# A change to a kernel

A Trainium2 kernel in raw Bass. Each change is traced through the code before it is run; then its result is given, and at the end why.

## The inputs

From the reference program:

~~~python
kernel_name = 'mk_gnn_ffn_d2_gnn_r16_1f936d'
~~~

The reference program's inputs, by name, type and shape:

~~~text
x: float32 [625, 512]
src: int32 [20000]
dst: int32 [20000]
L0_gnn_W_conv: float32 [512, 128]
L0_gnn_b_conv: float32 [128]
L0_gnn_W_lin: float32 [128, 512]
L0_gnn_b_lin: float32 [512]
L0_ffn_Wa: float32 [3, 160, 160]
L0_ffn_ba: float32 [3, 160]
L0_ffn_Ws: float32 [3, 160, 160]
L0_ffn_bs: float32 [3, 160]
L1_gnn_W: float32 [3, 512, 512]
L1_gnn_b: float32 [3, 512]
L1_ffn_Wr: float32 [15, 512]
L1_ffn_br: float32 [15]
L1_ffn_W1: float32 [16, 512, 2048]
L1_ffn_b1: float32 [16, 2048]
L1_ffn_W2: float32 [16, 2048, 512]
L1_ffn_b2: float32 [16, 512]
~~~

## The kernel

This version passes the check below. Parts that the changes do not touch are left out, as marked.

~~~python
from contextlib import ExitStack
import numpy as np
import concourse.bass as bass
from concourse import mybir
F32 = mybir.dt.float32
BF16 = mybir.dt.bfloat16
F16 = mybir.dt.float16
I32 = mybir.dt.int32
U32 = mybir.dt.uint32
ALU = mybir.AluOpType
ACT = mybir.ActivationFunctionType
AX = mybir.AxisListType
N_NODES, DIM, N_EDGES = 625, 512, 20000
NCH = 5
NC = N_NODES // NCH
KD = DIM // 128
HALF = (N_NODES + 1) // 2
NPAD = 2 * HALF
HALVES = ((0, HALF), (HALF, N_NODES))
EPS = 1e-5
RING = 4
GROUP = RING * NC
EG = N_EDGES // GROUP
# ... lines 24 to 28 left out
GM, GT = 128, GE - 128
CASES = 4
# ... lines 31 to 33 left out
NE, HID = 16, 2048
MH = HID // 128
SA, SB_ = 64, 32
ROWS = SA + SB_
FIXED = 2
MORE = (N_NODES - 1) // SA
# ... lines 40 to 46 stand in the diff
        ctx.enter_context(nc.allow_non_contiguous_dma(reason="small bias columns"))
        def sb(name, shape, dt=F32):
            return ctx.enter_context(nc.sbuf_tensor(name, shape, dt))
        def sem(name):
            return ctx.enter_context(nc.semaphore(name))
        w1_sb = [sb(f"w1_{b}", [128, KD, HID]) for b in range(2)]
        w2_sb = [sb(f"w2_{b}", [128, MH, DIM]) for b in range(2)]
        xs = sb("xs", [128, NCH, DIM])
        xn = sb("xn", [128, NCH, DIM])
        XT = sb("XT", [128, 4 * NPAD])
        H = sb("H", [128, NCH * DIM])
        FB = sb("FB", [128, 4 * NPAD])
        C = sb("C", [128, NCH, NPAD])
        G = sb("G", [128, KD * DIM])
        ident = sb("ident", [128, 128])
# ... lines 62 to 67 left out
        iota = sb("iota", [128, NPAD], F16)
# ... lines 69 to 81 left out
        small = sb("small", [128, 760])
        ranges = sb("ranges", [1, 3, NCH], I32)
        npairs_t = sb("npairs_t", [1, 1], I32)
        home = small[:, 728:744]
        thr = small[:, 640:656]
# ... lines 87 to 92 stand in the diff
        assert RING * (SW + DW) // 2 <= 1512
        loops = G[:, 0:NCH * NC].bitcast(BF16)
        ident16 = loops[0:NC, GROUP:GROUP + NC]
        wconv = H[:, 1880:1880 + DIM].rearrange("p (k n) -> p k n", k=KD)
# ... lines 97 to 122 left out
        fold = FB[:, DIM:DIM + 16]
        lgT = FB[:, 640:640 + N_NODES]
        wr_nat = XT[0:15, 1280:1280 + DIM]
        h_sb = H[:, 0:3 * DIM].rearrange("p (t n) -> p t n", t=3)
        xT = [H[:, 1536 + b * KD * SA:1536 + (b + 1) * KD * SA].rearrange("p (k s) -> p k s", k=KD) for b in range(2)]
# ... lines 128 to 145 stand in the diff
            names = " ".join(f"d{i}" for i in range(len(dims)))
            if len(dims) > 1:
                v = v.rearrange(f"p ({names}) -> p {names}", **{f"d{i}": d for i, d in enumerate(dims)})
            return v
        leaf = sv(150, NCH, NE)
        keys = sv(716, NCH)
        oh16 = small[:, 230:230 + NCH * NE // 2].bitcast(BF16).rearrange("p (c e) -> p c e", e=NE)
        s_edges, s_x, s_wconv, s_blin, s_cols = (sem(n) for n in ("edges_in", "x_in", "wconv_in", "blin_in", "cols_in"))
        s_wlin, s_ffnw, s_win, s_gw, s_bg2 = (sem(n) for n in ("wlin_in", "ffnw_in", "win_in", "gnnw_in", "bg2_in"))
        s_w1 = [sem(f"w1_in{b}") for b in range(2)]
        s_w2 = [[sem(f"w2_in{b}_{q}") for q in range(4)] for b in range(2)]
        s_iota, s_ident, s_rev, s_ones, s_loops, s_winz = (sem(n) for n in
            ("iota_ready", "ident_ready", "rev_ready", "ones_ready", "loops_ready", "win_cleared"))
        s_pool = sem("pool_chain")
        s_wz = sem("ffn_weights_cleared")
        s_dve = sem("dve_chain")
        s_var, s_std, s_ln = sem("var_ready"), sem("std_ready"), sem("layernorm_ready")
        s_tp, s_tpc = sem("transposed"), sem("transposed_copied")
        s_h0, s_h0c = sem("h0_ready"), sem("h0_copied")
        s_onehot, s_used = sem("onehot_ready"), sem("onehot_used")
        s_er, s_mm, s_ecol, s_mmrow, s_range = (sem(n) for n in ("edge_floats", "group_min_max", "edge_columns", "min_max_rows", "ranges_ready"))
        s_near, s_dhot, s_go = sem("square_distances"), sem("target_onehot_ready"), sem("group_start")
        s_blk, s_h0s = sem("block_counted"), sem("h0_scaled")
        s_sq, s_disc, s_ct, s_turned, s_A = (sem(n) for n in
            ("sqrt_degree_ready", "inverse_ready", "block_scaled", "block_turned", "adjacency_ready"))
        s_agg0, s_agg0c, s_lin, s_x1 = sem("agg0_ready"), sem("agg0_copied"), sem("lin_ready"), sem("x1_ready")
# ... lines 172 to 178 stand in the diff
        s_lg, s_oh, s_rank, s_table = (sem(n) for n in ("logits", "onehot16", "ranks", "table_ready"))
# ... lines 180 to 193 stand in the diff
        def rows16(n):
            return ((0, n // 16 * 16), (n // 16 * 16, n))
        n_ffnw = [0]
        @block.sync
        def _(sp):
            for i, e in enumerate((src, dst)):
                sp.dma_start(ei[:, i, :], e.rearrange("(g e) -> g e", e=GROUP)).then_inc(s_edges, 16)
            xv = x.rearrange("(c p) d -> p c d", p=NC)
            for a, b in rows16(NC):
                sp.dma_start(xs[a:b, :, :], xv[a:b]).then_inc(s_x, 16)
            sp.dma_start(wconv, Wconv.rearrange("(k p) n -> p k n", p=128)).then_inc(s_wconv, 16)
            sp.wait_ge(s_wz, 1)
            sp.dma_start(bconv_c[:, :], bconv.rearrange("(p a) -> p a", a=1)).then_inc(s_cols, 16)
            for l in range(2):
                sp.dma_start(bg_c[:, l, :], bg[l, :].rearrange("(k p) -> p k", p=128)).then_inc(s_cols, 16)
            sp.dma_start(br_b[0:NC, :], br.rearrange("(a n) -> a n", a=1).to_broadcast([NC, 15])).then_inc(s_cols, 16)
# ... lines 210 to 228 left out
            sp.wait_ge(s_winz, 1)
            for q, (w, b) in enumerate(((Wa, ba), (Ws, bs))):
                for s in range(2):
                    for f0, i0 in ((0, 0), (2, 35)):
                        for f in range(2):
                            r = 2 * (f0 + f) + s
                            sp.dma_start(win[r:r + 1, 2 * q + s, :], w[0, :, i0 + f:i0 + f + 1].rearrange("o a -> a o")).then_inc(s_win, 16)
                    sp.dma_start(win[8 + s:9 + s, 2 * q + s, :], b[0:1, :]).then_inc(s_win, 16)
            for b in range(2):
                for k in range(KD):
                    sp.dma_start(w1_sb[b][:, k, :], W1[b, k * 128:(k + 1) * 128, :]).then_inc(s_w1[b], 16)
                for q in range(4):
                    sp.dma_start(w2_sb[b][:, 4 * q:4 * q + 4, :],
                                 W2[b, q * DIM:(q + 1) * DIM, :].rearrange("(p m) n -> p m n", p=128)).then_inc(s_w2[b][q], 16)
            sp.wait_ge(s_blk, NCH)
            sp.dma_start(blin_b[0:NC, :], blin.rearrange("(a n) -> a n", a=1).to_broadcast([NC, DIM])).then_inc(s_blin, 16)
            sp.wait_ge(s_h0, 2)
            sp.dma_start(wlin, Wlin).then_inc(s_wlin, 16)
            sp.wait_ge(s_y3, 3)
            for l in range(3):
                if l:
                    sp.wait_ge(s_gh, NCH * l)
                sp.dma_start(Gw, Wg[l].rearrange("(k p) n -> p k n", p=128)).then_inc(s_gw, 16)
                if l == 0:
# ... lines 253 to 259 stand in the diff
                for b in range(2):
                    done = 2 * p + b + 1
                    e = sp.value_load(tab[0:1, bass.ds(done + 1, 1)], min_val=0, max_val=NE - 1)
                    for k in range(KD):
                        if k < KD - 1:
                            sp.wait_ge(s_w1u, (done - 1) * (KD - 1) + k + 1)
                        else:
                            sp.wait_ge(s_h, done * 2)
                        sp.dma_start(w1_sb[b][:, k, :], W1[bass.ds(e, 1), k * 128:(k + 1) * 128, :].rearrange("a p n -> (a p) n")).then_inc(s_w1[b], 16)
                    for q in range(4):
# ... lines 270 to 280 stand in the diff
            def link(ins):
                n[0] += 1
                ins.then_inc(s_pool, 1)
                pool.wait_ge(s_pool, n[0])
            nc.gpsimd.iota(iota_i[:, :], pattern=[[1, NPAD]], base=0, channel_multiplier=0).then_inc(s_iota, 1)
            nc.gpsimd.iota(part_i, pattern=[[0, 1]], base=0, channel_multiplier=1)
            nc.gpsimd.iota(rev_i, pattern=[[0, NCH * 4], [-1, 16]], base=16, channel_multiplier=0).then_inc(s_rev, 1)
# ... lines 288 to 297 left out
            nc.gpsimd.memset(S[:, :, NPAD:SW], 1.0).then_inc(s_ones, 1)
            link(nc.gpsimd.memset(loops[:, :], 0.0))
            nc.gpsimd.affine_select(out=ident16, in_=ident16, compare_op=ALU.not_equal, fill=1.0, base=0,
                                    pattern=[[-1, NC]], channel_multiplier=1).then_inc(s_loops, 1)
            nc.gpsimd.memset(G[:, 1024:1024 + 4 * GE], 0.0).then_inc(s_winz, 1)
            pool.wait_ge(s_blk, NCH)
# ... lines 304 to 309 stand in the diff
            def sqrt_var(batches=ALL_CHUNKS):
                for first, end in batches:
                    batch_no[0] += 1
                    act.wait_ge(s_var, batch_no[0])
                    nc.scalar.activation(rstd[0:NC, first:end], rstd[0:NC, first:end], ACT.Sqrt).then_inc(s_std, 1)
            tp_no = [0]
            def copy_chunk(c, bank):
                tp_no[0] += 1
                act.wait_ge(s_tp, tp_no[0])
                nc.scalar.activation(XTn[:, :, c * NC:(c + 1) * NC], P[:, bank, 0:KD * NC].rearrange("p (k n) -> p k n", k=KD),
                                     ACT.Copy).then_inc(s_tpc, 1)
# ... lines 321 to 326 left out
            def target_onehots(t):
# ... lines 328 to 331 left out
                with act.Fori(0, length) as u:
                    act.wait_ge(s_dhot, (base + u) * ACT_D + ACT_D)
                    act.sem_inc(s_go, 1)
# ... lines 335 to 402 left out
            nc.scalar.activation(lgT[:, 0:4 * NC], P[:, 7, 0:4 * NC], ACT.Copy).then_inc(s_lgc, 1)
            copy_chunk(4, 6)
            nc.scalar.activation(rstd[0:1, 0:1], ones[0:1, 0:1], ACT.Gelu)
            act.sem_inc(s_ycp, 1)
            act.wait_ge(s_table, 1)
            last = act.value_load(npairs_t[0:1, 0:1], min_val=NE // 2 - 1, max_val=MAX_PAIRS - 1)
            def tile_out(p, b, end=False):
                i = 2 * p + b
                more = end and b == 0
                act.wait_ge(s_bTc, i + 1)
# ... lines 413 to 419 left out
                if more:
                    act.wait_ge(s_hTB, 1)
                    for m in range(MH):
                        c = 4 * (m % 4) + m // 4
# ... lines 424 to 435 stand in the diff
            for b in range(2):
                tile_out(last, b, end=True)
        @block.tensor
        def _(pe):
# ... lines 440 to 444 left out
            for i in range(2):
                for j in range(RING):
                    at = (i * RING + j) * EG
# ... lines 448 to 450 left out
            for i in range(2):
                mm = nc.tensor.matmul(P[0:1, 7, i * EG:(i + 1) * EG], stats[0:EG, 0, i:i + 1], ident[0:EG, 0:EG], start=True, stop=True)
            mm.then_inc(s_mmrow, 1)
# ... lines 454 to 488 left out
            def conv_chunk(c, bank, at):
                pe.wait_ge(s_tpc, c + 1)
                for k in range(KD):
                    mm = nc.tensor.matmul(P[0:NC, bank, at:at + 128], XTn[:, k, c * NC:(c + 1) * NC],
# ... lines 493 to 498 left out
            for k in range(5):
                bank, at = (6, k * 128) if k < 4 else (7, 128)
# ... lines 501 to 529 left out
            for c in range(NCH):
                for i, (a, b) in enumerate(HALVES):
                    mm = nc.tensor.matmul(P[:, 2 + i, 0:b - a], h0[0:NC, c, :], C[0:NC, c, a:b], start=(c == 0), stop=(c == NCH - 1))
# ... lines 533 to 548 left out
            for g in range(4 * NT):
# ... lines 550 to 557 left out
                if layer == 0:
                    w = win[:, t, 0:GM] if t < CASES else win_tail.rearrange("p c n -> p (c n)")
                    mm = nc.tensor.matmul(bank, w, fT[:, a:b], start=True, stop=True)
                elif t < CASES:
                    tail = slice(t * GT, (t + 1) * GT)
                    nc.tensor.matmul(bank, wmid[:, t // 2, :], ffn_features(0, t)[:, a:b], start=True, stop=False)
                    mm = nc.tensor.matmul(bank, wmid[tail, 2, :], ffn_features(0, CASES)[tail, a:b], start=False, stop=True)
                else:
                    nc.tensor.matmul(bank, wmid[:, 4, :], ffn_features(0, CASES)[:, a:b], start=True, stop=False, skip_group_check=True)
                    for c in range(CASES):
                        mm = nc.tensor.matmul(P[c * GT:(c + 1) * GT, g % 8, 0:b - a], wmid[:, 3, c * GT:(c + 1) * GT],
                                              ffn_features(0, c)[:, a:b], start=False, stop=True, skip_group_check=True)
                mm.then_inc(s_fm, 1)
            for h, (a, b) in enumerate(HALVES):
# ... lines 572 to 574 left out
                for t in range(NT):
                    mm = nc.tensor.matmul(P[0:2 * CASES, 4 + h, 0:b - a], w3_T[:, t, :], ffn_features(1, t)[:, a:b],
# ... lines 577 to 586 left out
            def gnn_h(l, first=False):
                pe.wait_ge(s_gw, 16 * (l + 1))
                for c in range(NCH):
                    if first:
                        pe.wait_ge(s_tpc, NCH + c + 1)
                    for k in range(KD):
                        if not first and c == 0 and k in (0, KD - 1):
                            pe.wait_ge(s_gac, l * (2 * KD) - (2 if k == 0 else 0))
                        mm = nc.tensor.matmul(P[0:NC, c, :], XTn[:, k, c * NC:(c + 1) * NC], Gw[:, k, :], start=(k == 0), stop=(k == KD - 1))
                    mm.then_inc(s_gh, 1)
            gnn_h(0, first=True)
            with pe.Fori(0, 2) as l:
                for g in range(2 * KD):
                    m, (a, b) = g // 2, HALVES[g % 2]
                    for c in range(NCH):
                        if g == 0:
                            pe.wait_ge(s_ghc, l * NCH + c + 1)
                        mm = nc.tensor.matmul(P[:, (5 + g) % 8, 0:b - a], Hn[0:NC, c, m * 128:(m + 1) * 128], C[0:NC, c, a:b],
# ... lines 605 to 607 left out
            for t in range(NCH):
                for c in range(NCH):
                    if t == 0:
                        pe.wait_ge(s_ghc, 2 * NCH + c + 1)
                    mm = nc.tensor.matmul(P[0:NC, (5 + t) % 8, :], C[0:NC, c, t * NC:(t + 1) * NC], Hn[0:NC, c, :],
                                          start=(c == 0), stop=(c == NCH - 1))
                mm.then_inc(s_ga, 1)
            def logits(bank, a, b):
                for k in range(KD):
                    mm = nc.tensor.matmul(P[32 * k:32 * (k + 1), bank, 0:b - a], wr_T[:, k, :], XTn[:, k, a:b], start=True, stop=True)
# ... lines 618 to 620 left out
            for c in range(4):
                pe.wait_ge(s_ln, 3 * NCH + c + 1)
# ... lines 623 to 625 left out
            pe.wait_ge(s_ln, 4 * NCH)
# ... lines 627 to 639 left out
            for j in range(NCH):
                mm = nc.tensor.matmul(P[:, 6, (j + 1) * NE:(NCH + 1) * NE], ones16[0:NC, :],
                                      oh16[0:NC, j:j + 1, :].to_broadcast([NC, NCH - j, NE]), start=False, stop=(j == NCH - 1), skip_group_check=True)
            mm.then_inc(s_rank, 1)
            pe.wait_ge(s_b1, 16)
# ... lines 645 to 684 stand in the diff
                w1b = w1_sb[b][:, :, :].rearrange("p k (q n) -> p k q n", q=4)
                def first_a(h, k):
                    for g in range(2):
                        mm = nc.tensor.matmul(P[g * SA:(g + 1) * SA, h, :], xT[b][:, k, :], w1a[:, k, h, g],
                                              start=(k == 0), stop=(k == KD - 1))
                    if k == KD - 1:
                        mm.then_inc(s_h, 1)
                    elif h == 1:
                        mm.then_inc(s_w1u, 1)
                def first_b(k):
                    for g in range(4):
                        mm = nc.tensor.matmul(P[g * SB_:(g + 1) * SB_, 2, :], xTB[:, k, :], w1b[:, k, g],
                                              start=(k == 0), stop=(k == KD - 1))
                    if k == KD - 1:
                        mm.then_inc(s_hB, 1)
                def turn(to, h):
                    for j in range(4):
                        t = nc.tensor.transpose(P[:, to, j * 128:(j + 1) * 128], h_sb[:, h, j * 128:(j + 1) * 128], ident[:, :])
                    return t
                for k in range(KD):
# ... lines 705 to 711 stand in the diff
                        first_b(k)
# ... lines 713 to 732 stand in the diff
                            mm = nc.tensor.matmul(P[g * SA:(g + 1) * SA, 7, 0:256], hT[:, m, :], w2_sb[b][:, m, g * 256:(g + 1) * 256],
# ... lines 734 to 763 stand in the diff
                    mm.then_inc(s_l2B, 1)
# ... lines 765 to 785 stand in the diff
            def link(ins):
                n[0] += 1
                ins.then_inc(s_dve, 1)
                dve.wait_ge(s_dve, n[0])
            tt, ts, stt = nc.vector.tensor_tensor, nc.vector.tensor_scalar, nc.vector.scalar_tensor_tensor
            dve.wait_ge(s_edges, 32)
            link(nc.vector.tensor_copy(er, ei))
            dve.sem_inc(s_er, 1)
            nc.vector.tensor_reduce(stats[0:EG, 0, 0:1], er[:, 1, :], AX.X, ALU.min)
            nc.vector.tensor_reduce(stats[0:EG, 0, 1:2], er[:, 1, :], AX.X, ALU.max).then_inc(s_mm, 1)
# ... lines 796 to 804 left out
            first = iota[0:1, 0:NCH * NC].rearrange("p (t n) -> p t n", n=NC)[:, :, 0:1].to_broadcast([1, NCH, EG])
# ... lines 806 to 821 left out
            link(ts(cnt, cnt, 1.0, None, ALU.max))
            dve.wait_ge(s_ones, 3)
            link(nc.vector.tensor_tensor_scan(cum5, ones[0:1, 0:NCH], cnt, 0.0, ALU.mult, ALU.add))
            nc.vector.tensor_copy(ranges[0:1, 0, :], lo)
# ... lines 826 to 835 stand in the diff
                lo_g = dve.value_load(ranges[0:1, 0, t:t + 1], min_val=0, max_val=EG - 1)
                length = dve.value_load(ranges[0:1, 1, t:t + 1], min_val=1, max_val=EG)
                base = dve.value_load(ranges[0:1, 2, t:t + 1], min_val=0, max_val=NCH * EG)
                even = t * NC - t % 2
                with dve.Fori(0, length) as u:
# ... lines 841 to 850 left out
            def norm(chunk_ready=None, batches=ALL_CHUNKS):
                for first, end in batches:
                    for c in range(first, end):
                        if chunk_ready:
                            chunk_ready(c)
                        last = nc.vector.bn_stats(stats[0:NC, c, :], xs[0:NC, c, :])
                    link(last)
                    for c in range(first, end):
                        last = nc.vector.bn_aggr(mv[0:NC, c, :], stats[0:NC, c, :])
# ... lines 860 to 881 left out
            for c in range(NCH):
                last = tt(xs[0:NC, c, :], xs[0:NC, c, :], blin_b[0:NC, :], ALU.add)
# ... lines 884 to 919 left out
            ts(y3T[:, 0:HALF], P[0:2 * CASES, 4, 0:HALF], b3_c[:, 0:1], None, ALU.add).then_inc(s_y3c, 1)
# ... lines 921 to 935 left out
            tt(xs[0:NC, :, 128:160], xs[0:NC, :, 128:160], oh[0:NC].rearrange("p (c s) n -> p c (s n)", s=2), ALU.add)
            link(tt(xs[0:NC, :, 160:161], xs[0:NC, :, 160:161], car[0:NC, :].unsqueeze(2), ALU.add))
            norm()
            with dve.Fori(0, 3) as l:
                for c in range(NCH):
# ... lines 941 to 946 stand in the diff
                link(tt(xn[0:NC, c, :], P[0:NC, (5 + c) % 8, :], bg2_b[0:NC, :], ALU.add))
                stt(xs[0:NC, c, :], xn[0:NC, c, :], 0.0, xs[0:NC, c, :], ALU.max, ALU.add).then_inc(s_x3, 1)
                dve.wait_ge(s_x3, c + 1)
            norm(x3_chunk, LAST_CHUNKS)
            dve.wait_ge(s_lgT, 2)
            nc.vector.tensor_copy(lgT[:, 4 * NC:N_NODES], P[:, 0, 0:NC]).then_inc(s_lgc, 1)
# ... lines 953 to 959 left out
            for d in range(4):
# ... lines 961 to 963 left out
                if d == 0:
                    nc.vector.tensor_copy(right[:, :, :, 1], here)
                    link(ts(right[:, :, :, 0], here, -1.0, 1.0, ALU.mult, ALU.add))
                else:
# ... lines 968 to 973 stand in the diff
            cmpo = sv(518, TAB + 2 - NE, NE)
            more, last2, tmp = small[:, 744:750], small[:, 750:751], small[:, 752:756]
            ts(thr[:, :], iota[:, 0:16], float(SA), None, ALU.mult)
            dve.wait_ge(s_rank, 1)
# ... lines 978 to 998 left out
            tt(sel[0:NC], iota[0:NC, 0:SA].unsqueeze(1).to_broadcast([NC, NCH, SA]),
               le[0:NC, :].unsqueeze(2).to_broadcast([NC, NCH, SA]), ALU.is_equal).then_inc(s_sel, 1)
# ... lines 1001 to 1005 left out
            nc.vector.tensor_copy(eid[:, 0:NE], iota[:, 0:NE])
            link(nc.vector.tensor_reduce(tmp[:, 0:1], top[:, :], AX.X, ALU.add))
            link(tt(cmpo[:], cnt16[:, :].unsqueeze(1).to_broadcast([128, TAB + 2 - NE, NE]),
                    iota[:, 0:TAB + 2 - NE].unsqueeze(2).to_broadcast([128, TAB + 2 - NE, NE]), ALU.is_le))
# ... lines 1010 to 1016 stand in the diff
            link(nc.vector.tensor_reduce(tmp[:, 1:2], row, AX.X, ALU.add))
            link(tt(one, one, at2, ALU.subtract))
            tt(tmp[:, 2:3], tmp[:, 1:2], tmp[:, 0:1], ALU.subtract)
            link(tt(tmp[:, 3:4], last2, tmp[:, 0:1], ALU.subtract))
            link(stt(pos, one, tmp[:, 3:4], iota[:, 0:TAB + 2], ALU.mult, ALU.add))
            link(stt(eidf, one, tmp[:, 2:3], eid, ALU.mult, ALU.add))
            nc.vector.tensor_copy(tab[0:1, :], eidf[0:1, :]).then_inc(s_table, 1)
            link(ts(row, pos, float(NE), float(SB_), ALU.min, ALU.mult))
# ... lines 1025 to 1053 stand in the diff
                for t in range(2):
# ... lines 1055 to 1092 stand in the diff
def kernel(**inputs):
    import numpy as _np
    import concourse.bacc as _bacc
    from concourse import mybir as _mybir
# ... lines 1097 to 1107 left out
~~~

## The check

Each version is built for the chip and then run in the instruction-level simulator with its race detector on. The run must end, and the outputs must be finite and agree with the reference within bounds. A version can fail by a data race, a semaphore race, a deadlock, NaN or inf, wrong values, a read of memory that it has not written, or a refusal by the build. The simulator fills memory that was never written with NaN and refuses most reads of bytes that still belong to an earlier tile.

## Change 1, to the kernel above

~~~diff
--- before.py
+++ after.py
@@ -40,7 +40,7 @@
 MAX_PAIRS = NE // 2 + -(-MORE // 2)
 TAB = 2 * MAX_PAIRS
 ROUND = 12582912.0
-FREE_BANKS = ((0, 1), (2, 5), (3, 4), (6, 7))
+EMPTY = 8192.0
 def build(nc, x, src, dst, Wconv, bconv, Wlin, blin, Wa, ba, Ws, bs, Wg, bg, Wr, br, W1, b1, W2, b2, out):
     ctx = ExitStack()
     with ctx:
@@ -87,6 +87,7 @@
         tab = small[0:1, 684:684 + TAB + 2].bitcast(I32)
         offs = small[:, 518:518 + (TAB + 2) * NCH].rearrange("p (t c) -> p t c", c=NCH)
         P = ctx.enter_context(nc.psum_tensor("P", [128, 8, 512], F32))
+        x_dram = nc.dram_tensor("normed_rows", [N_NODES, DIM], F32, kind="Internal").ap()
         sqd = H[:, 1512:1512 + ACT_D * DW // 2].bitcast(BF16).rearrange("p (r n) -> p r n", r=ACT_D)
         S = H[:, 0:RING * SW // 2].bitcast(BF16).rearrange("p (r n) -> p r n", r=RING)
         D = H[:, RING * SW // 2:RING * (SW + DW) // 2].bitcast(BF16).rearrange("p (r n) -> p r n", r=RING)
@@ -128,18 +129,27 @@
         xTB = H[:, 2048:2048 + KD * SB_].rearrange("p (k s) -> p k s", k=KD)
         hT = FB[:, 0:MH * SA].rearrange("p (m s) -> p m s", m=MH)
         hTB = FB[:, MH * SA:MH * ROWS].rearrange("p (m s) -> p m s", m=MH)
-        y_sb = XT[:, 1024:1280]
-        y_sbB = XT[:, 1280:1280 + DIM]
+        y_sb = [XT[:, 1024 + b * 256:1280 + b * 256] for b in range(2)]
+        y_sbB = XT[:, 384:512]
         sel = XT[:, 1792:1792 + NCH * SA].rearrange("p (c s) -> p c s", c=NCH)
-        selB = XT[:, 0:NCH * SB_].rearrange("p (c s) -> p c s", c=NCH)
+        x_row = XT[:, 0:256]
+        x_rowB = XT[:, 256:384]
+        in_tile = C[:, :, :].rearrange("p c n -> p (c n)")[:, 0:(TAB + 2) * NCH].rearrange("p (t c) -> p t c", c=NCH)
+        tok_tile = C[:, :, :].rearrange("p c n -> p (c n)")[:, 160:160 + (TAB + 2) * NCH].rearrange("p (t c) -> p t c", c=NCH)
+        slots = C[:, :, :].rearrange("p c n -> p (c n)")[:, 320:320 + NCH * SA].rearrange("p (c s) -> p c s", c=NCH)
+        slotsB = C[:, :, :].rearrange("p c n -> p (c n)")[:, 640:640 + NCH * SB_].rearrange("p (c s) -> p c s", c=NCH)
+        rows_f = C[:, :, :].rearrange("p c n -> p (c n)")[:, 800:800 + 2 * (TAB + 2)].rearrange("p (a t) -> p a t", a=2)
+        rows_i = C[:, :, :].rearrange("p c n -> p (c n)")[:, 860:860 + 2 * (TAB + 2)].bitcast(I32).rearrange("p (a t) -> p a t", a=2)
+        row_in, row_out = (C[:, :, :].rearrange("p c n -> p (c n)")[:, 920 + i:921 + i].bitcast(I32) for i in range(2))
+        row_inB, row_outB = (C[:, :, :].rearrange("p c n -> p (c n)")[:, 922 + i:923 + i].bitcast(I32) for i in range(2))
+        spos = C[:, :, :].rearrange("p c n -> p (c n)")[:, 930:930 + NCH]
         b1_nat = G[0:4 * NE, 0:DIM]
-        b1T = G[:, 512:768]
-        bT = [G[:, 768 + b * MH:768 + (b + 1) * MH] for b in range(2)]
-        b2_sb = G[0:NE, 1024:1024 + DIM]
-        bsel = G[0:NE, 1536:1536 + SA]
-        maps = C[:, :, :].rearrange("p c n -> p (c n)")
-        key_row, slot_of, slot_ofB = (maps[:, i * NPAD:i * NPAD + N_NODES] for i in range(3))
-        part, part64, part32, part_t = (small[:, 756 + i:757 + i] for i in range(4))
+        b1T = G[:, 512:512 + NE * (MH + 1)].rearrange("p (e m) -> p e m", e=NE)
+        b1T_flat = G[:, 512:512 + NE * (MH + 1)]
+        bT = [G[:, 800 + b * (MH + 1):800 + (b + 1) * (MH + 1)] for b in range(2)]
+        b2_rows = G[:, 1024:1024 + DIM]
+        part, half_of, quarter_of, part_t = (small[:, 756 + i:757 + i] for i in range(4))
+        token = small[:, 721:721 + NCH]
         def sv(at, *dims):
             n = int(np.prod(dims))
             v = small[:, at:at + n]
@@ -172,7 +182,7 @@
         s_feat, s_fT, s_fTc, s_wmid, s_wmidc = (sem(n) for n in ("feat_ready", "featT", "featT_copied", "wmid_T", "wmid_copied"))
         s_fm, s_fd, s_fa, s_y3 = sem("ffn_mm"), sem("ffn_dve_copied"), sem("ffn_act_copied"), sem("ffn_out_ready")
         s_fTz = sem("inputs_cleared")
-        s_sel, s_selB = sem("tile_selector_ready"), sem("more_selector_ready")
+        s_sel = sem("tile0_selector_ready")
         s_y3c, s_wint = sem("ffn_out_copied"), sem("win_tail_copied")
         s_xsum = sem("x1_plus_norm")
         s_gh, s_ghc, s_ga, s_gac, s_x3 = (sem(n) for n in ("gnn_h", "gnn_h_copied", "gnn_agg", "gnn_agg_copied", "x3_ready"))
@@ -180,14 +190,17 @@
         s_wrz, s_fold, s_lgT, s_lgc = (sem(n) for n in ("router_cleared", "fold_ready", "logits_by_feature", "logits_copied"))
         s_b2, s_b1, s_b1T, s_b1Tc = (sem(n) for n in
             ("b2_in", "b1_in", "b1_transposed", "b1_copied"))
-        s_krow, s_slot, s_bsel, s_comb, s_add = (sem(n) for n in
-            ("key_rows", "slot_map_ready", "bias_selector_ready", "rows_combined", "rows_added"))
+        s_b2z, s_xst, s_ost, s_slots, s_rows, s_idx = (sem(n) for n in
+            ("b2_cleared", "normed_stored", "x3_stored", "slots_ready", "slot_rows", "row_numbers"))
+        s_xr, s_xrB, s_rowB = sem("tile_rows_in"), sem("more_rows_in"), sem("more_cleared")
+        s_yst, s_ystB = [sem(f"tile_out_stored{b}") for b in range(2)], sem("more_out_stored")
+        s_ycpB, s_rin = sem("more_out_copied"), sem("row_numbers_picked")
+        s_xrow, s_xrowc = sem("tile0_rows"), sem("tile0_rows_copied")
         s_xT, s_xTc = sem("tile_transposed"), sem("tile_copied")
         s_h, s_hc, s_hT, s_gelu, s_l2 = (sem(n) for n in ("hidden_bank", "hidden_copied", "hidden_transposed", "gelu_done", "expert_out"))
         s_bTc, s_ycp, s_w1u = sem("tile_bias_copied"), sem("y_copied"), sem("w1_rows_used")
         s_xTB, s_xTBc, s_hB, s_hBc, s_hTB, s_geluB, s_l2B = (sem(n) for n in ("more_transposed",
             "more_copied", "more_hidden", "more_hidden_copied", "more_hidden_transposed", "more_gelu", "more_out"))
-        s_fin, s_out = sem("final_ready"), sem("out_stored")
         block = ctx.enter_context(nc.Block())
         ALL_CHUNKS = ((0, NCH),)
         LAST_CHUNKS = ((0, 3), (3, 4), (4, 5))
@@ -253,7 +266,15 @@
                     sp.dma_start(bg2_b[0:NC, :], bg[2:3, :].to_broadcast([NC, DIM])).then_inc(s_bg2, 16)
             sp.wait_ge(s_gh, NCH * 3)
             sp.dma_start(b1_nat, b1.rearrange("e (q n) -> (e q) n", q=4)).then_inc(s_b1, 16)
-            sp.dma_start(b2_sb, b2).then_inc(s_b2, 16)
+            sp.wait_ge(s_b2z, 1)
+            sp.dma_start(b2_rows[0:NE, :], b2).then_inc(s_b2, 16)
+            for c in range(NCH):
+                sp.wait_ge(s_x3, c + 1)
+                for a, b in rows16(NC):
+                    sp.dma_start(out[c * NC + a:c * NC + b, :], xs[a:b, c, :]).then_inc(s_ost, 16)
+                sp.wait_ge(s_ln, 3 * NCH + c + 1)
+                for a, b in rows16(NC):
+                    sp.dma_start(x_dram[c * NC + a:c * NC + b, :], xn[a:b, c, :]).then_inc(s_xst, 16)
             sp.wait_ge(s_table, 1)
             last = sp.value_load(npairs_t[0:1, 0:1], min_val=NE // 2 - 1, max_val=MAX_PAIRS - 1)
             with sp.Fori(0, last) as p:
@@ -270,11 +291,6 @@
                         sp.wait_ge(s_l2, 4 * (done - 1) + q + 1)
                         sp.dma_start(w2_sb[b][:, 4 * q:4 * q + 4, :],
                                      W2[bass.ds(e, 1), q * DIM:(q + 1) * DIM, :].rearrange("a (p m) n -> p (a m) n", p=128)).then_inc(s_w2[b][q], 16)
-            for c in range(NCH):
-                sp.wait_ge(s_fin, c + 1)
-                for i, (a, b) in enumerate(rows16(NC)):
-                    sp.dma_start(out[c * NC + a:c * NC + b, :], xs[a:b, c, :]).then_inc(s_out, 16)
-            sp.wait_ge(s_out, 16 * 2 * NCH)
         @block.gpsimd
         def _(pool):
             n = [0]
@@ -304,6 +320,54 @@
             nc.gpsimd.memset(fT, 0.0).then_inc(s_fTz, 1)
             pool.wait_ge(s_fTc, 1)
             nc.gpsimd.tensor_tensor(xs[0:NC, :, :], xs[0:NC, :, :], xn[0:NC, :, :], ALU.add).then_inc(s_xsum, 1)
+            pool.wait_ge(s_gh, NCH * 3)
+            nc.gpsimd.memset(b2_rows, 0.0).then_inc(s_b2z, 1)
+            pool.sem_inc(s_yst[0], 16)
+            pool.sem_inc(s_yst[1], 16)
+            pool.wait_ge(s_xst, 16 * 2 * NCH)
+            pool.wait_ge(s_table, 1)
+            last = pool.value_load(npairs_t[0:1, 0:1], min_val=NE // 2 - 1, max_val=MAX_PAIRS - 1)
+            pool.wait_ge(s_idx, 2)
+            def pick(to, which, i, count):
+                nc.gpsimd.tensor_copy(to, rows_i[:, which, bass.ds(i, 1)]).then_inc(s_rin, 1)
+                pool.wait_ge(s_rin, count)
+            def gather(i, count):
+                pick(row_in, 0, i, count)
+                nc.gpsimd.indirect_dma_start(out=x_row, out_offset=None, in_=x_dram.rearrange("t (g n) -> (t g) n", g=2),
+                                             in_offset=bass.IndirectOffsetOnAxis(ap=row_in, axis=0),
+                                             bounds_check=2 * N_NODES - 1, oob_is_err=False).then_inc(s_xr, 16)
+            def scatter(i, b, count):
+                pick(row_out, 0, i, count)
+                nc.gpsimd.indirect_dma_start(out=out.rearrange("t (g n) -> (t g) n", g=2),
+                                             out_offset=bass.IndirectOffsetOnAxis(ap=row_out, axis=0), in_=y_sb[b], in_offset=None,
+                                             bounds_check=2 * N_NODES - 1, oob_is_err=False, compute_op=ALU.add).then_inc(s_yst[b], 16)
+            pool.wait_ge(s_xT, 1)
+            gather(1, 1)
+            pick(row_inB, 1, 2 * last, 2)
+            pool.wait_ge(s_rowB, 1)
+            nc.gpsimd.indirect_dma_start(out=x_rowB, out_offset=None, in_=x_dram.rearrange("t (g n) -> (t g) n", g=4),
+                                         in_offset=bass.IndirectOffsetOnAxis(ap=row_inB, axis=0),
+                                         bounds_check=4 * N_NODES - 1, oob_is_err=False).then_inc(s_xrB, 16)
+            pool.wait_ge(s_ost, 16 * 2 * NCH)
+            with pool.Fori(0, last) as p:
+                for b in range(2):
+                    i = 2 * p + b
+                    pool.wait_ge(s_xT, i + 2)
+                    gather(i + 2, 2 * i + 3)
+                    pool.wait_ge(s_ycp, i + 2)
+                    scatter(i, b, 2 * i + 4)
+            pool.wait_ge(s_ycp, 2 * last + 2)
+            scatter(2 * last, 0, 4 * last + 3)
+            pick(row_outB, 1, 2 * last, 4 * last + 4)
+            pool.wait_ge(s_ycpB, 1)
+            nc.gpsimd.indirect_dma_start(out=out.rearrange("t (g n) -> (t g) n", g=4),
+                                         out_offset=bass.IndirectOffsetOnAxis(ap=row_outB, axis=0), in_=y_sbB, in_offset=None,
+                                         bounds_check=4 * N_NODES - 1, oob_is_err=False, compute_op=ALU.add).then_inc(s_ystB, 16)
+            pool.wait_ge(s_ycp, 2 * last + 3)
+            scatter(2 * last + 1, 1, 4 * last + 5)
+            for b in range(2):
+                pool.wait_ge(s_yst[b], 16 * last + 32)
+            pool.wait_ge(s_ystB, 16)
         @block.scalar
         def _(act):
             batch_no = [0]
@@ -424,12 +488,12 @@
                         g = nc.scalar.activation(hTB[:, m, :], P[:, 0, c * SB_:(c + 1) * SB_], ACT.Gelu, bias=bT[b][:, m:m + 1])
                         if m % 4 == 3:
                             g.then_inc(s_geluB, 1)
+                act.wait_ge(s_yst[b], 16 * p + 16)
                 act.wait_ge(s_l2, 4 * i + 4)
+                nc.scalar.activation(y_sb[b], P[:, 7, 0:256], ACT.Copy).then_inc(s_ycp, 1)
                 if more:
                     act.wait_ge(s_l2B, 1)
-                    for g in range(4):
-                        nc.scalar.activation(y_sbB[g * SB_:(g + 1) * SB_, g * 128:(g + 1) * 128], P[g * SB_:(g + 1) * SB_, 5, 0:128], ACT.Copy)
-                nc.scalar.activation(y_sb, P[:, 7, 0:256], ACT.Copy).then_inc(s_ycp, 1)
+                    nc.scalar.activation(y_sbB, P[:, 5, 0:128], ACT.Copy).then_inc(s_ycpB, 1)
             with act.Fori(0, last) as p:
                 for b in range(2):
                     tile_out(p, b)
@@ -645,40 +709,31 @@
             for r in range(4):
                 t = nc.tensor.transpose(P[:, 5, r * 4 * NE:(r + 1) * 4 * NE], b1_nat.rearrange("p (n r) -> p r n", r=4)[:, r, :], ident[0:4 * NE, 0:4 * NE])
             t.then_inc(s_b1T, 1)
-            def select(i):
-                pe.wait_ge(s_sel, i + 1)
-                for k in range(KD):
-                    for c in range(NCH):
-                        mm = nc.tensor.matmul(P[:, 6, k * SA:(k + 1) * SA], xn[0:NC, c, k * 128:(k + 1) * 128], sel[0:NC, c, :],
-                                              start=(c == 0), stop=(c == NCH - 1))
-                mm.then_inc(s_xT, 1)
+            def turn_rows(i):
+                for j in range(2):
+                    t = nc.tensor.transpose(P[:, 6, 256 + j * 128:256 + (j + 1) * 128], x_row[:, j * 128:(j + 1) * 128], ident[:, :])
+                t.then_inc(s_xT, 1)
             keep_warm(4, xn[0:NC, 0, :], bank=4)
-            select(0)
+            pe.wait_ge(s_sel, 1)
             for c in range(NCH):
-                mm = nc.tensor.matmul(P[:, 2 + 2 * (c // 4), (c % 4) * NC:(c % 4 + 1) * NC], keys[0:NC, c:c + 1].to_broadcast([NC, 128]),
-                                      ident[0:NC, 0:NC], start=True, stop=True)
-            mm.then_inc(s_krow, 1)
-            pe.wait_ge(s_b2, 16)
+                for g in range(2):
+                    mm = nc.tensor.matmul(P[g * SA:(g + 1) * SA, 6, 0:256], sel[0:NC, c, :], xn[0:NC, c, g * 256:(g + 1) * 256],
+                                          start=(c == 0), stop=(c == NCH - 1))
+            mm.then_inc(s_xrow, 1)
+            pe.wait_ge(s_xrowc, 1)
+            turn_rows(0)
+            pe.wait_ge(s_slots, 1)
+            for which, n, at in ((0, SA, slots), (1, SB_, slotsB)):
+                for c in range(NCH):
+                    for g in range(128 // n):
+                        mm = nc.tensor.matmul(P[g * n:(g + 1) * n, 7, which * 32:which * 32 + TAB + 2], at[0:NC, c, :],
+                                              tok_tile[0:NC, :, c], start=(c == 0), stop=(c == NCH - 1), skip_group_check=True)
+            mm.then_inc(s_rows, 1)
             pe.wait_ge(s_table, 1)
             last = pe.value_load(npairs_t[0:1, 0:1], min_val=NE // 2 - 1, max_val=MAX_PAIRS - 1)
-            def combine(c, banks, more=False):
-                for g in range(2):
-                    mm = nc.tensor.matmul(P[0:NC, banks[g], 0:256], slot_of[g * SA:(g + 1) * SA, c * NC:(c + 1) * NC],
-                                          y_sb[g * SA:(g + 1) * SA, :], start=True, stop=not more, skip_group_check=more)
-                if more:
-                    for g in range(2):
-                        mm = nc.tensor.matmul(P[0:NC, banks[g], 0:256], slot_ofB[:, c * NC:(c + 1) * NC],
-                                              y_sbB[:, g * 256:(g + 1) * 256], start=False, stop=True, skip_group_check=True)
-                mm.then_inc(s_comb, 1)
             def tile(p, b, end=False):
                 i = 2 * p + b
                 more = end and b == 0
-                def combine_last(c):
-                    if c == 0:
-                        pe.wait_ge(s_slot, i + 1)
-                        pe.wait_ge(s_ycp, i + 1)
-                    pe.wait_ge(s_add, 5 * i + c + 1)
-                    combine(c, (2, 5), more=end and b == 1)
                 pe.wait_ge(s_xTc, i + 1)
                 pe.wait_ge(s_w1[b], 16 * KD * (p + 1))
                 w1a = w1_sb[b][:, :, :].rearrange("p k (h g n) -> p k h g n", h=2, g=2)
@@ -705,7 +760,6 @@
                     first_a(0, k)
                 if more:
                     pe.wait_ge(s_xTBc, 1)
-                    pe.wait_ge(s_add, 5 * i + 1)
                 for k in range(KD):
                     first_a(1, k)
                     if more:
@@ -713,20 +767,18 @@
                     if k == 0:
                         pe.wait_ge(s_hc, 2 * i + 1)
                         turn(3, 0).then_inc(s_hT, 1)
-                if not more:
-                    combine_last(0)
+                pe.wait_ge(s_bTc, i + 1)
+                pe.wait_ge(s_ycp, i + 1)
+                for g in range(2):
+                    nc.tensor.matmul(P[g * SA:(g + 1) * SA, 7, 0:256], bT[b][:, MH:MH + 1].to_broadcast([128, SA]),
+                                     b2_rows[:, g * 256:(g + 1) * 256], start=True, stop=False)
+                if not (end and b):
+                    pe.wait_ge(s_xr, 16 * i + 16)
+                    turn_rows(i + 1)
                 pe.wait_ge(s_hc, 2 * i + 2)
                 turn(4, 1).then_inc(s_hT, 1)
-                if not (end and b):
-                    select(i + 1)
-                if not more:
-                    combine_last(1)
                 def second_a(q):
                     pe.wait_ge(s_w2[b][q], 16 * (p + 1))
-                    if q == 0:
-                        pe.wait_ge(s_bsel, i + 1)
-                        for g in range(2):
-                            nc.tensor.matmul(P[g * SA:(g + 1) * SA, 7, 0:256], bsel, b2_sb[:, g * 256:(g + 1) * 256], start=True, stop=False)
                     pe.wait_ge(s_gelu, 4 * i + q + 1)
                     for m in range(4 * q, 4 * q + 4):
                         for g in range(2):
@@ -734,30 +786,22 @@
                                                   start=False, stop=(m == MH - 1))
                     mm.then_inc(s_l2, 1)
                 def second_b(q):
+                    pe.wait_ge(s_geluB, q + 1)
                     if q == 0:
                         for g in range(4):
-                            nc.tensor.matmul(P[g * SB_:(g + 1) * SB_, 5, 0:128], bsel[:, 0:SB_], b2_sb[:, g * 128:(g + 1) * 128], start=True, stop=False)
-                    pe.wait_ge(s_geluB, q + 1)
+                            nc.tensor.matmul(P[g * SB_:(g + 1) * SB_, 5, 0:128], bT[b][:, MH:MH + 1].to_broadcast([128, SB_]),
+                                             b2_rows[:, g * 128:(g + 1) * 128], start=True, stop=False)
                     for m in range(4 * q, 4 * q + 4):
                         for g in range(4):
                             mm = nc.tensor.matmul(P[g * SB_:(g + 1) * SB_, 5, 0:128], hTB[:, m, :], w2_sb[b][:, m, g * 128:(g + 1) * 128],
                                                   start=False, stop=(m == MH - 1))
                     return mm
-                pe.wait_ge(s_ycp, i + 1)
                 second_a(0)
                 if more:
                     pe.wait_ge(s_hBc, 1)
                     turn(0, 2).then_inc(s_hTB, 1)
-                    combine_last(0)
                 for q in range(1, 4):
-                    if not more:
-                        combine_last(q + 1)
-                    elif q == 3:
-                        pe.wait_ge(s_add, 5 * i + 6)
                     second_a(q)
-                    if more and q < 3:
-                        combine_last(2 * q - 1)
-                        combine_last(2 * q)
                 if more:
                     for q in range(4):
                         mm = second_b(q)
@@ -765,21 +809,12 @@
             with pe.Fori(0, last) as p:
                 for b in range(2):
                     tile(p, b)
-            pe.wait_ge(s_selB, 1)
-            for k in range(KD):
-                for c in range(NCH):
-                    t = nc.tensor.matmul(P[:, 1, k * SB_:(k + 1) * SB_], xn[0:NC, c, k * 128:(k + 1) * 128], selB[0:NC, c, :],
-                                         start=(c == 0), stop=(c == NCH - 1))
+            pe.wait_ge(s_xrB, 16)
+            pe.wait_ge(s_hc, 4 * last)
+            t = nc.tensor.transpose(P[:, 1, 0:128], x_rowB, ident[:, :])
             t.then_inc(s_xTB, 1)
             for b in range(2):
                 tile(last, b, end=True)
-            pe.wait_ge(s_slot, 2 * last + 3)
-            pe.wait_ge(s_ycp, 2 * last + 3)
-            pe.wait_ge(s_add, 10 * last + 11)
-            for c in range(NCH):
-                if c == 4:
-                    pe.wait_ge(s_fin, 1)
-                combine(c, FREE_BANKS[c % 4])
         @block.vector
         def _(dve):
             n = [0]
@@ -826,10 +861,6 @@
             nc.vector.tensor_copy(ranges[0:1, 1, :], cnt)
             tt(ranges[0:1, 2, :], cum5, cnt, ALU.subtract).then_inc(s_range, 1)
             dve.wait_ge(s_range, 1)
-            link(ts(part_t, part, float(SA), None, ALU.is_ge))
-            link(stt(part64, part_t, -float(SA), part, ALU.mult, ALU.add))
-            link(ts(part_t, part64, float(SB_), None, ALU.is_ge))
-            link(stt(part32, part_t, -float(SB_), part64, ALU.mult, ALU.add))
             dve.sem_inc(s_used, RING)
             dve.sem_inc(s_dhot, ACT_D)
             def onehots(t):
@@ -941,6 +972,13 @@
                     dve.wait_ge(s_gh, l * NCH + c + 1)
                     ts(Hn[0:NC, c, :], P[0:NC, c, :], dis_c[0:NC, c:c + 1], None, ALU.mult).then_inc(s_ghc, 1)
             nc.vector.tensor_reduce(fold, ident[:, :].rearrange("p (k o) -> p o k", k=4)[:, 0:16, :], AX.X, ALU.add).then_inc(s_fold, 1)
+            link(ts(part_t, part, 32.0, None, ALU.is_ge))
+            ts(half_of, part, 64.0, -2.0, ALU.is_ge, ALU.add)
+            link(stt(quarter_of, part, 64.0, part_t, ALU.is_ge, ALU.add))
+            link(stt(quarter_of, part, 96.0, quarter_of, ALU.is_ge, ALU.add))
+            link(ts(quarter_of, quarter_of, -4.0, None, ALU.add))
+            link(ts(token, iota[:, 0:NCH], float(NC), part, ALU.mult, ALU.add))
+            ts(token, token, 1.0, None, ALU.add)
             dve.wait_ge(s_bg2, 16)
             def x3_chunk(c):
                 dve.wait_ge(s_ga, 4 * KD + c + 1)
@@ -968,6 +1006,7 @@
                     link(tt(right[:, :, :, 1], level[d][0:NC], here, ALU.mult))
                     link(tt(right[:, :, :, 0], level[d][0:NC], right[:, :, :, 1], ALU.subtract))
             nc.vector.tensor_copy(oh16[0:NC], leaf[0:NC]).then_inc(s_oh, 1)
+            nc.vector.memset(x_rowB, 0.0).then_inc(s_rowB, 1)
             cnt16, top, big, cap, jump, extra = (sv(230 + 16 * i, NE) for i in (3, 4, 5, 6, 7, 8))
             cmp, val, le = sv(374, NE, MORE), sv(518, NCH, NE), keys
             eid, pos, row, one, cmpq = (small[:, 374 + 28 * i:374 + 28 * (i + 1)] for i in range(5))
@@ -1010,7 +1049,7 @@
             link(nc.vector.tensor_reduce(eid[:, NE:TAB + 2], cmpo[:], AX.X, ALU.add))
             link(ts(eid, eid, float(NE - 1), None, ALU.min))
             at2 = cmpq
-            eidf, slotA, slotB = eid, pos, row
+            eidf = eid
             link(ts(at2, iota[:, 0:TAB + 2], last2, None, ALU.is_equal))
             ts(one, iota[:, 0:TAB + 2], tmp[:, 0:1], None, ALU.is_equal)
             link(tt(row, eid, at2, ALU.mult))
@@ -1025,29 +1064,35 @@
             link(stt(one, pos, float(SA), row, ALU.mult, ALU.add))
             link(tt(offs[0:NC], keys[0:NC, :].unsqueeze(1).to_broadcast([NC, TAB + 2, NCH]),
                     one[0:NC, :].unsqueeze(2).to_broadcast([NC, TAB + 2, NCH]), ALU.subtract))
-            def selector(to, n, i, first):
-                off = small[0:NC, bass.ds(518 + i * NCH, NCH)]
-                return tt(to[0:NC], iota[0:NC, first:first + n].unsqueeze(1).to_broadcast([NC, NCH, n]),
-                          off.unsqueeze(2).to_broadcast([NC, NCH, n]), ALU.is_equal)
             dve.wait_ge(s_b1T, 1)
-            nc.vector.tensor_copy(b1T.rearrange("p (e r) -> p r e", r=4), P[:, 5, 0:256].rearrange("p (r e) -> p r e", r=4)).then_inc(s_b1Tc, 1)
+            nc.vector.tensor_copy(b1T[:, :, 0:MH].rearrange("p e (q r) -> p e q r", r=4),
+                                  P[:, 5, 0:256].rearrange("p (r e q) -> p e q r", r=4, q=4))
+            nc.vector.tensor_copy(b1T[:, :, MH], ident[:, 0:NE]).then_inc(s_b1Tc, 1)
             def copy_inputs(i, b):
                 dve.wait_ge(s_xT, i + 1)
-                nc.vector.tensor_copy(xT[b], P[:, 6, 0:KD * SA].rearrange("p (k s) -> p k s", k=KD)).then_inc(s_xTc, 1)
+                nc.vector.tensor_copy(xT[b].rearrange("p (g j) s -> p j g s", g=2),
+                                      P[:, 6, 256:512].rearrange("p (j g s) -> p j g s", j=2, g=2)).then_inc(s_xTc, 1)
             dve.wait_ge(s_table, 1)
+            dve.wait_ge(s_xrow, 1)
+            nc.vector.tensor_copy(x_row, P[:, 6, 0:256]).then_inc(s_xrowc, 1)
             copy_inputs(0, 0)
-            selector(sel, SA, 1, 0).then_inc(s_sel, 1)
+            link(ts(in_tile[0:NC], offs[0:NC], 0.0, None, ALU.is_ge))
+            link(stt(in_tile[0:NC], offs[0:NC], float(ROWS), in_tile[0:NC], ALU.is_lt, ALU.mult))
+            link(tt(offs[0:NC], offs[0:NC], in_tile[0:NC], ALU.mult))
+            link(nc.vector.tensor_reduce(spos[0:NC, :], offs[0:NC].rearrange("p t c -> p c t"), AX.X, ALU.add))
+            tt(tok_tile[0:NC], in_tile[0:NC], token[0:NC, :].unsqueeze(1).to_broadcast([NC, TAB + 2, NCH]), ALU.mult)
+            tt(slots[0:NC], iota[0:NC, 0:SA].unsqueeze(1).to_broadcast([NC, NCH, SA]),
+               spos[0:NC, :].unsqueeze(2).to_broadcast([NC, NCH, SA]), ALU.is_equal)
+            tt(slotsB[0:NC], iota[0:NC, SA:ROWS].unsqueeze(1).to_broadcast([NC, NCH, SB_]),
+               spos[0:NC, :].unsqueeze(2).to_broadcast([NC, NCH, SB_]), ALU.is_equal).then_inc(s_slots, 1)
+            dve.wait_ge(s_rows, 1)
+            for which, per, of in ((0, 2.0, half_of), (1, 4.0, quarter_of)):
+                v = P[:, 7, which * 32:which * 32 + TAB + 2]
+                link(ts(rows_f[:, which, :], v, 0.5, EMPTY, ALU.is_lt, ALU.mult))
+                link(stt(rows_f[:, which, :], v, per, rows_f[:, which, :], ALU.mult, ALU.add))
+                ts(rows_i[:, which, :], rows_f[:, which, :], of, None, ALU.add).then_inc(s_idx, 1)
             dve.wait_ge(s_b1Tc, 1)
             last = dve.value_load(npairs_t[0:1, 0:1], min_val=NE // 2 - 1, max_val=MAX_PAIRS - 1)
-            dve.wait_ge(s_krow, 1)
-            nc.vector.tensor_copy(key_row[:, 0:4 * NC], P[:, 2, 0:4 * NC])
-            link(nc.vector.tensor_copy(key_row[:, 4 * NC:N_NODES], P[:, 4, 0:NC]))
-            ts(slotA, one, part64, None, ALU.add)
-            ts(slotB, one, part32, float(SA), ALU.add, ALU.add)
-            nc.vector.memset(XT[:, 1024:1280 + DIM], 0.0)
-            link(nc.vector.memset(slot_of, 0.0))
-            dve.sem_inc(s_slot, 1)
-            dve.sem_inc(s_add, 1)
             def tile_copies(p, b, end=False):
                 i = 2 * p + b
                 e = dve.value_load(tab[0:1, bass.ds(i, 1)], min_val=0, max_val=NE - 1)
@@ -1055,38 +1100,19 @@
                     dve.wait_ge(s_h, 2 * i + t + 1)
                     nc.vector.tensor_copy(h_sb[:, t, :].rearrange("p (r n) -> p r n", r=4), P[:, t, :].rearrange("p (n r) -> p r n", r=4)).then_inc(s_hc, 1)
                     if t == 0:
-                        nc.vector.tensor_copy(bT[b], b1T[:, bass.ds(e * MH, MH)]).then_inc(s_bTc, 1)
-                        ts(bsel, part[0:NE, :].to_broadcast([NE, SA]), eidf[0:NE, bass.ds(i, 1)], None, ALU.is_equal).then_inc(s_bsel, 1)
+                        nc.vector.tensor_copy(bT[b], b1T_flat[:, bass.ds(e * (MH + 1), MH + 1)]).then_inc(s_bTc, 1)
                 if end and b == 0:
                     dve.wait_ge(s_hB, 1)
                     nc.vector.tensor_copy(h_sb[:, 2, :].rearrange("p (r n) -> p r n", r=4), P[:, 2, :].rearrange("p (n r) -> p r n", r=4)).then_inc(s_hBc, 1)
                 if not (end and b):
                     copy_inputs(i + 1, 1 - b)
-                    if not (end and b == 0):
-                        selector(sel, SA, i + 2, 0).then_inc(s_sel, 1)
-                for c in range(NCH):
-                    dve.wait_ge(s_comb, 5 * i + c + 1)
-                    for g in range(2):
-                        half = xs[0:NC, c, g * 256:(g + 1) * 256]
-                        add = tt(half, half, P[0:NC, (2, 5)[g], 0:256], ALU.add)
-                    add.then_inc(s_add, 1)
-                if end and b == 0:
-                    ts(slot_ofB, key_row, slotB[:, bass.ds(i, 1)], None, ALU.is_equal)
-                ts(slot_of, key_row, slotA[:, bass.ds(i, 1)], None, ALU.is_equal).then_inc(s_slot, 1)
             with dve.Fori(0, last) as p:
                 for b in range(2):
                     tile_copies(p, b)
-            selector(selB, SB_, 2 * last, SA).then_inc(s_selB, 1)
             dve.wait_ge(s_xTB, 1)
             nc.vector.tensor_copy(xTB, P[:, 1, 0:KD * SB_].rearrange("p (k s) -> p k s", k=KD)).then_inc(s_xTBc, 1)
             for b in range(2):
                 tile_copies(last, b, end=True)
-            for c in range(NCH):
-                dve.wait_ge(s_comb, 10 * last + 11 + c)
-                for g in range(2):
-                    half = xs[0:NC, c, g * 256:(g + 1) * 256]
-                    add = tt(half, half, P[0:NC, FREE_BANKS[c % 4][g], 0:256], ALU.add)
-                add.then_inc(s_fin, 1)
 _INS = ["x", "src", "dst", "L0_gnn_W_conv", "L0_gnn_b_conv", "L0_gnn_W_lin", "L0_gnn_b_lin", "L0_ffn_Wa", "L0_ffn_ba",
         "L0_ffn_Ws", "L0_ffn_bs", "L1_gnn_W", "L1_gnn_b", "L1_ffn_Wr", "L1_ffn_br", "L1_ffn_W1", "L1_ffn_b1",
         "L1_ffn_W2", "L1_ffn_b2"]
~~~

### Trace

1. The hunks in diff order.
- Constants: `FREE_BANKS` goes, `EMPTY` comes.
- DRAM `x_dram` is added.
- Views: `y_sb` becomes two tiles; `x_row` and `x_rowB` sit in XT 0:384; slot and row tables sit in C; `b1T` becomes 16 x 17 columns at G 512:784; `bT` sits at G 800:834; `b2_rows` is G 1024:1536 over 128 partitions.
- Semaphores: `s_b2z`, `s_xst`, `s_ost`, `s_yst`, `s_xr`, `s_rin` and others are added; `s_krow`, `s_bsel`, `s_comb`, `s_add`, `s_fin` go.
- SP: waits `s_b2z`, loads b2, stores xs to `out` and xn to `x_dram`; the final stores go.
- Pool: clears `b2_rows`, then runs gathers and accumulating scatters.
- ACT: y copies are double buffered by `s_yst[b]`.
- PE: `select`, `combine` and the `s_b2` wait go; `turn_rows`, slot-row matmuls and a bias matmul through `bT[b][:, MH]` come.
- DVE: token numbers, slot tables and row indices come; selectors and adds go.

2. Does the row layout agree? The first tile writes `P[g * SA:(g + 1) * SA, 6, 0:256]` from columns g*256. `turn_rows` puts x[tok, g*256+j*128+p] at column 256+j*128+g*64+s, and `copy_inputs` maps "(g j) s" to k = 2g+j. For B, the row on partition 32g+s is quarter g, and its transpose is column g*32+s, which is `xTB[:, k, s]`. Both agree.

3. Are the indices right? The slot matmul yields token+1 or 0. For token 0 with `per` = 2, 2*1 + (-2) = 0 in the low half and 1 in the high half. For the last token, 2*625-1 = 1249 equals the bound. An empty slot gives 8192-2, above it, and `oob_is_err=False` is set. The quarters give 4*1-4+q. The arithmetic holds.

4. Is one token counted in two tiles? `in_tile` takes 0 <= offs < 96 for every tile. Starts are `pos*64 + min(pos,16)*32`: pos 15 is 1440, pos 16 is 1536, pos 17 is 1600. A token at key 1600 has offs 64 for pos 16 and 0 for pos 17, so `spos` sums to 64 and the token leaves its slot. The old selector read only 0..63 there. This hurts only if two extra tiles hold tokens, which depends on the input. It stays a possible wrong value.

5. Pool counts. `gather(1, 1)` makes `s_rin` 1 and `row_inB` makes it 2. With i=0 the picks wait 3 and 4, with i=1 they wait 5 and 6. After 2*last tiles the count is 4*last+2, and the tail uses +3, +4, +5. They match.

6. Cycle over gathers? `gather(1)` waits `s_xT` 1, made by `turn_rows(0)`. PE tile 0 waits `s_xr` 16, then raises `s_xT` to 2, and Pool gathers row set 2. In the last loop trip i = 2*last-1 gathers tile 2*last+1, which tile 2*last waits for at 16*(2*last)+16. That is met. `s_ycp` starts at 1 by ACT's `sem_inc`; PE tile i waits i+1, and ACT raises it to i+2 after the tile. Pool's seed of 16 lets ACT pass at p=0; at p=1 it needs the scatter of p=0. The tail waits 16*last+32: the seed, last scatters and one more. No cycle appears.

7. Is `row_out` overwritten under a scatter? `scatter(i)` reads it and the next `pick(row_out, ...)` writes it after `s_ycp` i+3. That came from ACT, which waited for the scatter of tile i-1, not of i. No wait observes scatter i. Whether the descriptor generator has consumed the indices by then is not stated for this indirect form. It is a second suspect. `row_in` is covered, since `s_xT` i+2 follows `s_xr` 16i+16.

8. PSUM. In bank 6, columns 256:512 are rewritten by `turn_rows(i+1)` after `s_xTc` i+1, so the copy of tile i is done. In bank 7, the slot rows are read by DVE before it raises `s_bTc` 1, and PE waits for `s_bTc` before its bias matmul. `x_rowB` goes to bank 1 after `s_hc` 4*last, when the copies of banks 0 and 1 are done. These close.

9. Who writes `b2_rows`, and who orders its read? Pool: `pool.wait_ge(s_gh, NCH * 3)`, then `memset(b2_rows, 0.0).then_inc(s_b2z, 1)`. SP: `sp.wait_ge(s_b2z, 1)`, then `sp.dma_start(b2_rows[0:NE, :], b2).then_inc(s_b2, 16)`. PE reads it in tile 0: `nc.tensor.matmul(P[...7, 0:256], bT[b][:, MH:MH + 1].to_broadcast(...), b2_rows[:, g * 256:(g + 1) * 256], ...)`. From `s_sel` on, the waits before that read are `s_sel`, `s_xrowc`, `s_slots`, `s_table`, `s_xTc`, `s_w1[b]`, `s_hc`, `s_bTc`, `s_ycp`. The diff removes `pe.wait_ge(s_b2, 16)` and adds no wait on `s_b2` anywhere.

10. Does another wait cover it transitively? `s_b1` 16 belongs to the DMA issued before b2. `s_xst` and `s_ost` belong to DMAs issued after it on the same SP queue; Pool's gathers wait for all of `s_xst`. The Trainium skill's DMA page says completion is not FIFO per issuing engine and that only the full increment shows that the data landed. And the chain `s_xst`, gather, `s_xr`, PE does not help here, since the first bias matmul precedes PE's first `s_xr` wait. `bT` and `ident` come through DVE and say nothing about b2. The old second reader `b2_sb` had exactly the removed wait. Omitted lines are unchanged and the old wait stood in PE; nothing printed replaces it. The suspicion stands: a DMA write and a PE read of G[0:16, 1024:1536] have no order.

11. Is the rest of `b2_rows` sound? Partitions 16..127 are zeroed, and `bT`'s column 16 is `ident[:, e]`, so the sum is b2[e]. `s_b2z` is observed by SP only; its DVE or PE path is likewise missing, so PE's read of the zeroed rows is ordered only after Pool's later work, seen through `s_xr`, which comes after the first read. That is the same defect again.

12. Weighing. The missing order on `b2_rows` exists on every schedule and is met at the first tile. The `row_out` reuse is possible but less sure, and the overlapping 96-wide windows need particular routing counts. In real time the b2 load probably lands early, so values would look right; the race detector is expected to report the unordered pair. The forecast is a data race on `b2_rows`.

Verdict before the run: it fails with a data race (chance of passing: 12 in 100).

### Result

The version failed with a data race.

~~~text
RaceCondition: Single-core race (core 0)
READ(G) without proper synchronization with prior op WRITE(G) which is Pool instruction #23, but this READ is only synchronized with Pool instructions through #22.
Prior Instruction I-363 :  PL Memset wait:S[gnn_h]>=15 out=[dt.float32@G_set+1024:[[2048, 128], [1, 512]]] mode=Const constant=0  update:S[b2_cleared]++1
Current Instruction I-2090 :  PE Matmult wait:S[y_copied]>=R[PE_tmp_2055] out=[dt.float32@P_set+3584:[[4096, 64], [1, 256]]] in=[dt.float32@G_set+1024:[[2048, 128], [1, 256]], dt.float32@G_set+816:[[2048, 128], [0, 64]]] start_tensor_calc=True stop_tensor_calc=False tile_size=(128, 64) tile_position=(0, 0) 
~~~

## Trying a fix

Step 9 found this fault. The prior write, I-363, is Pool's `memset(b2_rows, 0.0)`, Pool instruction #23; the read, I-2090, is PE's bias matmul at `G_set+1024`, ordered only through Pool #22. The deleted `pe.wait_ge(s_b2, 16)` must return: it orders the load, and through `s_b2z` the clear.

~~~diff
--- before.py
+++ after.py
@@ -730,4 +730,5 @@
                                               tok_tile[0:NC, :, c], start=(c == 0), stop=(c == NCH - 1), skip_group_check=True)
             mm.then_inc(s_rows, 1)
+            pe.wait_ge(s_b2, 16)
             pe.wait_ge(s_table, 1)
             last = pe.value_load(npairs_t[0:1, 0:1], min_val=NE // 2 - 1, max_val=MAX_PAIRS - 1)
~~~

One wait before the tiles covers every later bias matmul: Pool clears, SP sees `s_b2z` and loads, PE sees the full 16. Neither the clear nor the load depends on a later PE instruction, so no cycle arises. What the first fault may have hidden remains: the reuse of `row_out`, scatters into `out` that are in flight together, and the 96-wide windows for extra tiles. These keep the forecast well short of certain. Chance of passing: 66 in 100.

The patched version stopped with an error in the simulator.

~~~text
RuntimeError: Attempt to update semaphore #197 tile_out_stored0 in software dma but it must start at 0 and instead its value is 16
~~~

### A second try, on top of the first

The first fault is gone: the run now reaches the first scatter, and a second fault that the race hid shows. Pool executes `pool.sem_inc(s_yst[0], 16)` before any DMA uses that semaphore, so `scatter(0, 0, 2)` finds `tile_out_stored0` at 16, where a software DMA demands 0. `s_yst[1]` has the same seed and would stop at the next scatter. Without seeds, ACT at pair p needs the p earlier scatters of that buffer, 16*p, and the final wait needs last+1 scatters, 16*last+16. `s_xr`, `s_xrB` and `s_ystB` carry no seed. Step 7's reuse of `row_out` is mended too: Pool waits for each scatter before the next, which also keeps accumulates into `out` apart.

~~~diff
--- before.py
+++ after.py
@@ -323,6 +323,4 @@
             pool.wait_ge(s_gh, NCH * 3)
             nc.gpsimd.memset(b2_rows, 0.0).then_inc(s_b2z, 1)
-            pool.sem_inc(s_yst[0], 16)
-            pool.sem_inc(s_yst[1], 16)
             pool.wait_ge(s_xst, 16 * 2 * NCH)
             pool.wait_ge(s_table, 1)
@@ -356,16 +354,20 @@
                     gather(i + 2, 2 * i + 3)
                     pool.wait_ge(s_ycp, i + 2)
+                    pool.wait_ge(s_yst[1 - b], 16 * p + 16 * b)
                     scatter(i, b, 2 * i + 4)
             pool.wait_ge(s_ycp, 2 * last + 2)
+            pool.wait_ge(s_yst[1], 16 * last)
             scatter(2 * last, 0, 4 * last + 3)
             pick(row_outB, 1, 2 * last, 4 * last + 4)
             pool.wait_ge(s_ycpB, 1)
+            pool.wait_ge(s_yst[0], 16 * last + 16)
             nc.gpsimd.indirect_dma_start(out=out.rearrange("t (g n) -> (t g) n", g=4),
                                          out_offset=bass.IndirectOffsetOnAxis(ap=row_outB, axis=0), in_=y_sbB, in_offset=None,
                                          bounds_check=4 * N_NODES - 1, oob_is_err=False, compute_op=ALU.add).then_inc(s_ystB, 16)
             pool.wait_ge(s_ycp, 2 * last + 3)
+            pool.wait_ge(s_ystB, 16)
             scatter(2 * last + 1, 1, 4 * last + 5)
             for b in range(2):
-                pool.wait_ge(s_yst[b], 16 * last + 32)
+                pool.wait_ge(s_yst[b], 16 * last + 16)
             pool.wait_ge(s_ystB, 16)
         @block.scalar
@@ -489,5 +491,5 @@
                         if m % 4 == 3:
                             g.then_inc(s_geluB, 1)
-                act.wait_ge(s_yst[b], 16 * p + 16)
+                act.wait_ge(s_yst[b], 16 * p)
                 act.wait_ge(s_l2, 4 * i + 4)
                 nc.scalar.activation(y_sb[b], P[:, 7, 0:256], ACT.Copy).then_inc(s_ycp, 1)
~~~

Both store semaphores now start at 0 and move only by 16 per scatter. At p = 0 the ACT wait is for 0 and passes; later it counts exactly the earlier scatters of its buffer. Pool's new waits name scatters it has already issued, so no cycle arises, and each uncounted increment comes after the wait. The 96-wide windows of step 4 remain a risk to values for some routings, as does any fault behind the scatters. Chance of passing: 70 in 100.

The patched version passed the check.

The pass confirms that the returned `s_b2` wait and unseeded store semaphores are enough together with the added Pool waits; the patched version was not run on a chip. The patch cures both faults but adds order: Pool holds each scatter until the one before has landed, so neighbouring scatters no longer overlap. The results do not show that those waits are needed. The second try misnames the call that stopped: the loop passes `2 * i + 4`, so the first scatter is `scatter(0, 0, 4)`.

## Why change 1 failed

The rule comes from the first message and the code: a read must be ordered after every earlier write of its bytes by another engine or a DMA, here through a wait that covers the write or a chain through one. Before the change `pe.wait_ge(s_b2, 16)` gave PE that order for the load. Restored, it also orders the new clear, because SP issues the load only after `sp.wait_ge(s_b2z, 1)`; PE needs no wait of its own on `s_b2z`.

The second rule is the second message's, and the Trainium skill's DMA page gives it too: a software DMA's semaphore must be 0 at its first DMA use. A free buffer is therefore expressed here by a smaller count in the waiter, not by a seed on the DMA's semaphore.

For the first fault a chip has no such order either. The Trainium skill's overview says engines synchronize only through semaphores, and its DMA page says only the full increment shows that data landed. Stale bias rows are therefore possible there; how often is not run.

The trace in hindsight. The forecast before the run was right. Steps 9 and 10 decided it, by listing the PE waits before the bias matmul and finding neither `s_b2` nor a chain. Step 9 ended on the load against the matmul; the reported pair, Pool's memset against it, appears in step 11.

The trace missed the second fault. Step 6 counted Pool's seed of 16 on `s_yst` correctly, but did not ask whether a semaphore that a software DMA increments may be seeded.

Step 7's doubt about one shared `row_out` is not settled by these results: no run with one shared `row_out` reached a second scatter without the waits that the patched version adds between scatters.

Step 4's overlap of 96-wide windows follows from the printed starts and width; whether a token falls into it rests on left-out lines that form `keys`. The patched version does not touch that arithmetic, so its pass shows only that the tested inputs did not expose it.

To carry over. When a change moves a buffer's first read and drops the old reader's wait, list every writer of those bytes, a new clearing memset as well as the load, and find for each a wait, or a chain through one, on the reading engine before the first read. Check too that each semaphore a software DMA increments still stands at 0 at its first DMA use.
